# A change to a kernel

A Trainium2 kernel in raw Bass. Each change is traced through the code before it is run; then its result is given, and at the end why.

## The kernel

This version passes the check below. Parts that the changes do not touch are left out, as marked.

~~~python
from contextlib import ExitStack
import concourse.bass as bass
from concourse import mybir
ALU = mybir.AluOpType
ACT = mybir.ActivationFunctionType
AX = mybir.AxisListType
F32 = mybir.dt.float32
BF16 = mybir.dt.bfloat16
I32 = mybir.dt.int32
P = 128
SEQS, LENGTH, D = 8, 1024, 128
DI, NST, RANK, TAPS = 256, 16, 64, 4
HEADS, HD, EXPERTS, DF = 4, 32, 8, 512
EPS = 1e-5
HALF = 512
# ... lines 16 to 22 left out
def mamba(nc, sem, carrier, banks, sel, ident, half_neg, x, w_in_t, per_channel, w_x_t, w_dt_t, w_out_t, x1, late_loads, s_late):
    ctx = ExitStack()
    def sb(name, shape, dt=F32):
        return ctx.enter_context(nc.sbuf_tensor(name, shape, dt))
    with ctx:
# ... lines 28 to 71 left out
        on = sb("on", [P, TT, D])
# ... lines 73 to 137 left out
        def _(sp):
            for dst, src in ((w_in[:, :], w_in_t),
# ... lines 140 to 144 left out
                sp.dma_start(dst, src).then_inc(s_w, 16)
            def load_x(f):
                sp.dma_start(xin[:, :, :], x_t[bass.ds(f, 1)].rearrange("o p t d -> (o p) t d")).then_inc(s_xin, 16)
            def store_x1(t):
                for j in range(TT):
                    sp.dma_start(x1_t[bass.ds(t, 1), j].rearrange("o a l d -> (o a) l d"),
                                 x1t[:, j, :]).then_inc(s_x1st, 16)
            def step(g):
                if not isinstance(g, int) or g + 2 < STEPS:
                    sp.wait_ge(s_xn, g + 2)
                    load_x(g + 2)
                if isinstance(g, int) and g == 0:
                    for dst, src in late_loads:
                        sp.dma_start(dst, src).then_inc(s_late, 16)
                else:
                    sp.wait_ge(s_x1, g)
                    store_x1(g - 1)
                sp.dma_start(xres[:, :, :], x_t[bass.ds(g, 1)].rearrange("o p t d -> (o p) t d")).then_inc(s_xres, 16)
            load_x(0)
            sp.wait_ge(s_xn, 1)
            load_x(1)
            step(0)
            with sp.Fori(1, STEPS - 2) as g:
                step(g)
            step(STEPS - 2)
            step(STEPS - 1)
# ... lines 171 to 176 stand in the diff
                pe.wait_ge(s_xn, f + 1)
                if not isinstance(f, int) or f >= 1:
                    pe.wait_ge(s_sp, 2 * f)
                for t in range(TT):
                    mm = pe.transpose(m1[:, t * P:(t + 1) * P], xn[:, t, :], ident[:, :])
# ... lines 182 to 209 left out
            def spread(g, n):
# ... lines 211 to 217 left out
                pe.matmul(ps_b[n % 2][:, :], sel[:, n, :], rhs, start=True, stop=True).then_inc(s_brep, 1)
                if not early:
                    pe.wait_ge(s_cs, k - 1)
                pe.matmul(ps_c[n % 2][:, :], sel[:, NST + n, :], rhs, start=True, stop=True).then_inc(s_crep, 1)
# ... lines 222 to 271 left out
        def _(act):
            def f_xnT(f):
# ... lines 274 to 276 left out
                act.activation(xnT[:, :], m1[:, :], ACT.Copy).then_inc(s_xnT, 1)
            def f_xcp(f, c):
# ... lines 279 to 282 left out
                act.activation(xcp[:, c, TAPS - 1:], m1[:, :], ACT.Copy).then_inc(s_xcp, 1)
# ... lines 284 to 301 left out
            def f_split(f):
# ... lines 303 to 306 left out
                act.activation(bcf[0:32, :], m1[0:32, :], ACT.Copy).then_inc(s_hi, 1)
                if not isinstance(f, int) or f >= 1:
                    act.wait_ge(s_dt, 2 * f)
                act.activation(dlow[64:128, :], m1[64:128, :], ACT.Copy).then_inc(s_dlow, 1)
            def f_mid(f):
# ... lines 312 to 315 left out
                act.activation(mid0[:, :], res1[:, :], ACT.Copy).then_inc(s_mid, 1)
                act.activation(bcf[32:64, :], res1[:, :], ACT.Copy).then_inc(s_mid, 1)
# ... lines 318 to 338 left out
            def c_copy(g, n):
# ... lines 340 to 343 left out
                act.activation(crep[:, n % RING, :], ps_c[n % 2][:, :], ACT.Copy).then_inc(s_cs, 1)
# ... lines 345 to 366 left out
            act.activation(aneg[:, :, :], aneg[:, :, :], ACT.Copy, scale=-1.0).then_inc(s_aneg, 1)
# ... lines 368 to 374 left out
        def _(dve):
            def norm_stats(src, st, mean_var, s_bn, s_var, var_eps, count):
# ... lines 377 to 380 left out
                dve.sem_inc(carrier, 1)
# ... lines 382 to 386 left out
                dve.tensor_scalar(var_eps[:, :], mean_var[:, :, 1], EPS, None, ALU.add).then_inc(s_var, 1)
# ... lines 388 to 409 left out
            def f_tap(f, k):
                for c in range(CH):
# ... lines 412 to 415 left out
                    dve.scalar_tensor_tensor(out=cacc[:, c, :], in0=xcp[:, c, k:k + HALF], scalar=cw[:, c, k:k + 1],
                                             in1=cacc[:, c, :], op0=ALU.mult, op1=ALU.add).then_inc(s_tap, 1)
            def f_res(f):
# ... lines 419 to 423 left out
                dve.tensor_tensor(res1[:, :], m1[0:32, :], bcf[0:32, :], ALU.subtract).then_inc(s_res, 1)
            def f_lo(f):
                bcf = bcs[:, parity(f), :]
                dve.wait_ge(s_mid, 2 * f + 2)
                dve.tensor_tensor(bcf[64:96, :], res1[:, :], mid0[:, :], ALU.subtract).then_inc(s_bcs, 1)
            def f_delta(f):
# ... lines 430 to 433 left out
                dve.tensor_tensor(delta[:, parity(f), :, :], sp_abs[:, :, :], sp_relu[:, :, :], ALU.add).then_inc(s_delta, 1)
            def make_bx(g, n):
# ... lines 436 to 442 left out
                dve.tensor_tensor(bx[:, n % 2, :, :], u[:, parity(g), :, :], b, ALU.mult).then_inc(s_bx, 1)
            def scan(g, n):
# ... lines 445 to 450 left out
                for c in range(CH):
                    dve.tensor_tensor_scan(hbuf[:, n % RING, c, :], abuf[:, n % RING, c, :], bx[:, n % 2, c, :],
                                           hstate[:, bass.ds(g * (NST * CH) + n * CH + c, 1)],
                                           ALU.mult, ALU.add).then_inc(s_scan, 1)
# ... lines 455 to 459 left out
            def t_skip(t):
# ... lines 461 to 463 left out
                for c in range(CH):
                    dve.scalar_tensor_tensor(out=yd[:, c, :], in0=xc[:, parity(t), c, :], scalar=dpw[:, c:c + 1],
                                             in1=ps_y[c][:, :], op0=ALU.mult, op1=ALU.add).then_inc(s_yd, 1)
            def t_gate(t):
# ... lines 468 to 470 left out
                dve.tensor_tensor(yg[:, :, :], yd[:, :, :], zs[:, parity(t), :, :], ALU.mult).then_inc(s_yg, 1)
# ... lines 472 to 513 left out
            dve.memset(ccarry[:, 0:SEQS, :, :], 0.0).then_inc(s_consts, 1)
# ... lines 515 to 527 left out
        def _(pool):
            pool.memset(sel[:, :, :], 0.0).then_inc(s_sel0, 1)
            pool.memset(ident[:, :], 0.0).then_inc(s_sel0, 1)
# ... lines 531 to 533 left out
            for part in range(3):
# ... lines 535 to 537 left out
                pool.wait_ge(s_sel0, 3 + part)
            pool.sem_inc(s_sel, 1)
            def f_rstd(f):
                pool.wait_ge(s_fvar, f + 1)
                pool.tensor_tensor(rstd[:, :], vare[:, :], half_neg[:, :], ALU.pow).then_inc(s_frstd, 1)
            def f_u(f):
# ... lines 544 to 546 left out
                pool.tensor_tensor(u[:, parity(f), :, :], delta[:, parity(f), :, :], xc[:, parity(f), :, :], ALU.mult).then_inc(s_u, 1)
            def product(g, n):
# ... lines 549 to 554 left out
                pool.tensor_tensor(cm[:, n % RING, :, :], hbuf[:, n % RING, :, :], c, ALU.mult).then_inc(s_cm, 1)
            def t_rstd(t):
                pool.wait_ge(s_tvar, t + 1)
                pool.tensor_tensor(trstd[:, :], tvare[:, :], half_neg[:, :], ALU.pow).then_inc(s_trstd, 1)
            def t_add(t):
# ... lines 560 to 563 left out
                pool.tensor_tensor(x1t[:, :, :], on[:, :, :], xres[:, :, :], ALU.add).then_inc(s_x1, 1)
# ... lines 565 to 586 left out
POS = 16
CAP = SEQS * LENGTH + P
ROW = 2 * D + 1
QUADS = 18
TILES = 4 * QUADS
SCALE = HD ** -0.5
MASKED = -1e30
def attention(nc, sem, carrier, banks, ident, half_neg, w, shared, x1, routed):
    ctx = ExitStack()
    def sb(name, shape, dt=F32):
        return ctx.enter_context(nc.sbuf_tensor(name, shape, dt))
    with ctx:
        ps_s, ps_t, ps_o, ps_ot = banks[0:2], banks[2], banks[3], banks[4]
# ... lines 600 to 602 left out
        before = sb("before", [P, P], BF16)
# ... lines 604 to 626 left out
        rstd1 = sb("b_rstd1", [P, GT])
# ... lines 628 to 643 left out
        more = sb("more", [P, EXPERTS, SEQS * LENGTH // P])
        tiles = sb("tiles", [P, EXPERTS])
        tend = sb("tend", [P, EXPERTS])
        onesr = sb("onesr", [P, EXPERTS])
        full = sb("full", [P, TILES, EXPERTS])
        part = sb("part", [P, TILES, EXPERTS])
        te = sb("te", [P, TILES])
# ... lines 651 to 656 stand in the diff
        names = """masks_cleared masks_made kz_cleared xg_loaded0 xg_loaded1 b_stats b_variance b_rstd b_normed b_transposed
            xT_copied q_projected k_projected q_copied k_copied v_projected v_copied xb_ready scores max_found max_subtracted
# ... lines 659 to 665 stand in the diff
            return (j if isinstance(j, int) else j.guaranteed_mod_val) % 2
        def loads(j):
            return 8 * (j - parity(j)) + 16
        def past(j, n):
            if isinstance(j, int):
                return j >= n
            assert j.min_val >= n, "peel more groups"
            return True
# ... lines 674 to 683 left out
        def has(j):
            return not isinstance(j, int) or 0 <= j < GROUPS
        def lagged(part, j, i, lag):
            j, i = (j, i - lag) if i >= lag else (j - 1, i - lag + GT)
            if has(j):
                part(j, i)
        block = ctx.enter_context(nc.Block())
        @block.sync
        def _(sp):
            def load_x(j):
                if past(j, 2):
                    sp.wait_ge(S["b_normed"], j - 1)
                    sp.sem_inc(carrier, 1)
                    sp.wait_ge(S["b_stats"], 2 * (j - 1))
                    sp.sem_inc(carrier, 1)
                sp.dma_start(xg[:, parity(j), :, :], x1_g[bass.ds(j, 1)].rearrange("o p w d -> (o p) w d"))\
                  .then_inc(S[f"xg_loaded{parity(j)}"], 16)
            def load_pk(j):
                if past(j, 2):
                    sp.wait_ge(S[f"rows_scattered{parity(j)}"], 8 * GT * (j - parity(j)))
                    sp.sem_inc(carrier, 1)
# ... lines 705 to 713 left out
        def _(pe):
            def b_transpose(j):
# ... lines 716 to 718 left out
                if past(j, 4):
                    pe.wait_ge(S["yT_copied"], j - 3)
# ... lines 721 to 723 left out
            def project_q(j):
                pe.wait_ge(S["xT_copied"], j + 1)
                pe.matmul(ps_a[:, :], w["wqk"][:, 0:D], xT[:, :], start=True, stop=True).then_inc(S["q_projected"], 1)
            def project_k(j):
                pe.wait_ge(S["q_copied"], j + 1)
                pe.matmul(ps_a[:, :], w["wqk"][:, D:2 * D], xT[:, :], start=True, stop=True)\
                  .then_inc(S["k_projected"], 1)
# ... lines 731 to 765 left out
            def turn_o(j, i):
# ... lines 767 to 772 left out
            def project_o(j, i):
                pe.wait_ge(S["oT_copied"], j * GT + i + 1)
                if i == 0 and past(j, 1):
# ... lines 776 to 778 left out
            def turn_y(j):
                pe.wait_ge(S["y_ready"], j + 1)
                pe.wait_ge(S["v_copied"], at_most(j + 4, GROUPS))
                for w_ in range(GT):
                    mm = pe.transpose(ps_a[:, w_ * P:(w_ + 1) * P], pk[:, parity(j), w_, 0:D], ident[:, :])
                mm.then_inc(S["y_transposed"], 1)
            def logits(j):
                pe.wait_ge(S["yT_copied"], j + 1)
                if past(j, 1):
# ... lines 788 to 792 left out
            def ranks(j):
                pe.wait_ge(S["cum_ready"], j + 1)
                pe.matmul(ps_l[:, 64:64 + GT * EXPERTS], before[:, :], hot_h[:, :, :], start=True, stop=False)
                pe.matmul(ps_l[:, 64:64 + GT * EXPERTS], ones[:, :], cum_h[:, :, :], start=False, stop=True)\
# ... lines 797 to 804 stand in the diff
                        turn_y(j - 3)
                    if s == 1 and has(j - 3):
# ... lines 807 to 822 stand in the diff
            pe.wait_ge(S["dest_ready"], GROUPS)
            pe.matmul(ps_l[:, 0:EXPERTS], ones[:, :], cum_h[:, 0, :], start=True, stop=True)\
              .then_inc(S["counts_ready"], 1)
        @block.scalar
        def _(act):
            def copy_xT(j):
                act.wait_ge(S["b_transposed"], j + 1)
                if past(j, 1):
                    act.wait_ge(S["v_projected"], j)
                act.activation(xT[:, :], ps_a[:, :], ACT.Copy).then_inc(S["xT_copied"], 1)
            def copy_q(j):
                act.wait_ge(S["q_projected"], j + 1)
                if past(j, 2):
                    act.wait_ge(S["scores"], GT * (j - 1))
                act.activation(qT[:, parity(j), :], ps_a[:, :], ACT.Identity, bias=w["bqk"][:, 0:1])\
                   .then_inc(S["q_copied"], 1)
# ... lines 839 to 851 left out
            def copy_pT(j, i):
# ... lines 853 to 856 left out
                act.activation(pT[:, i % 2, :, :], ps_t[:, :].rearrange("p (h q) -> p h q", h=HEADS), ACT.Copy)\
                   .then_inc(S["pT_copied"], 1)
            def copy_oT(j, i):
# ... lines 860 to 863 left out
                act.activation(oT[:, i % 2, :], ps_ot[:, 0:P], ACT.Copy).then_inc(S["oT_copied"], 1)
            def copy_yT(j):
                act.wait_ge(S["y_transposed"], j + 1)
                if past(j, 1):
                    act.wait_ge(S["logits_ready"], j)
# ... lines 869 to 884 stand in the diff
            run_slots(slot, act)
        @block.vector
        def _(dve):
            def stats(src, st, mean_var, s_bn, s_var, var_eps, j):
# ... lines 889 to 892 left out
                dve.sem_inc(carrier, 1)
# ... lines 894 to 897 left out
                dve.tensor_scalar(var_eps[:, :], mean_var[:, :, 1], EPS, None, ALU.add).then_inc(s_var, 1)
# ... lines 899 to 901 left out
            def b_norm(j):
                dve.wait_ge(S["b_rstd"], j + 1)
                if past(j, 2):
                    dve.wait_ge(S["b_transposed"], j - 1)
                    dve.wait_ge(S["xb_ready"], j - 1)
                for t in range(GT):
                    i = dve.tensor_scalar(xn[:, parity(j), t, :], xg[:, parity(j), t, :], mv[:, t, 0:1],
                                          rstd[:, t:t + 1], ALU.subtract, ALU.mult)
                i.then_inc(S["b_normed"], 1)
            def copy_v(j):
# ... lines 912 to 915 left out
                dve.tensor_tensor(va[:, parity(j), :, :, 0:HD],
                                  ps_a[:, :].rearrange("p (w h e) -> p w h e", w=GT, h=HEADS),
                                  bias.broadcast_to([P, GT, HEADS, HD]), ALU.add).then_inc(S["v_copied"], 1)
            def less_max(j, i):
# ... lines 920 to 926 left out
                dve.tensor_tensor(sub[:, i % 2, :, :], sc, mx[:, i % 2, :].unsqueeze(2).broadcast_to([P, HEADS, P]),
                                  ALU.subtract).then_inc(S["max_subtracted"], 1)
# ... lines 929 to 939 left out
            def residual(j):
# ... lines 941 to 944 left out
                dve.tensor_tensor(r1[:, :, :], ps_p[:, :].rearrange("p (w d) -> p w d", w=GT), xb[:, parity(j), :, :],
                                  ALU.add).then_inc(S["r1_ready"], 1)
# ... lines 947 to 956 left out
            def choose(j):
                lg = ps_l[:, 0:GT * EXPERTS].rearrange("p (w e) -> p w e", w=GT)
                chain, c = S["route_chain"], 5
# ... lines 960 to 962 left out
                dve.tensor_reduce(lmax[:, :], lg, AX.X, ALU.max).then_inc(chain, 1)
                dve.wait_ge(chain, c * j + 1)
                dve.tensor_tensor(eq[:, :, :], lg, lmax[:, :].unsqueeze(2).broadcast_to([P, GT, EXPERTS]), ALU.is_equal)\
                   .then_inc(chain, 1)
                dve.wait_ge(chain, c * j + 2)
                order = shared["order"][:, :].unsqueeze(1).broadcast_to([P, GT, EXPERTS])
                dve.tensor_tensor(eqr[:, :, :], eq[:, :, :], order, ALU.mult).then_inc(chain, 1)
                dve.wait_ge(chain, c * j + 3)
                dve.tensor_reduce(rmax[:, :], eqr[:, :, :], AX.X, ALU.max).then_inc(chain, 1)
                dve.wait_ge(chain, c * j + 4)
                dve.tensor_tensor(hot[:, :, :], eqr[:, :, :], rmax[:, :].unsqueeze(2).broadcast_to([P, GT, EXPERTS]),
                                  ALU.is_equal).then_inc(chain, 1)
                dve.wait_ge(chain, c * j + 5)
# ... lines 976 to 987 left out
            def place(j):
# ... lines 989 to 995 left out
                dve.tensor_tensor(pose[:, :, :], pose[:, :, :], hot[:, :, :], ALU.mult).then_inc(S["row_ids"], 1)
                dve.wait_ge(S["row_ids"], 5 * j + 2)
                dve.tensor_reduce(dest[:, :], pose[:, :, :], AX.X, ALU.add).then_inc(S["row_ids"], 1)
                dve.wait_ge(S["row_ids"], 5 * j + 3)
                if past(j, 2):
                    dve.wait_ge(S[f"rows_scattered{parity(j)}"], 8 * GT * (j - parity(j)))
                dve.tensor_copy(desti[:, parity(j), :], dest[:, :]).then_inc(S["row_ids"], 1)
                dve.tensor_copy(pk[:, parity(j), :, 2 * D].bitcast(I32), shared["ids"][:, bass.ds(j * GT, GT)])\
# ... lines 1004 to 1006 left out
            def slot(j):
                for s in range(GT):
                    if has(j):
                        less_max(j, s)
                    if s == 0 and has(j + 1):
                        b_stats(j + 1)
                    if s == 0 and has(j - 2):
                        residual(j - 2)
                    if s == 1 and has(j + 1):
                        b_norm(j + 1)
                    if s == 1 and has(j - 3):
                        choose(j - 3)
                    if s == 2 and has(j - 2):
                        norm1(j - 2)
                    if s == 3 and has(j - 3):
                        place(j - 3)
# ... lines 1023 to 1028 stand in the diff
            dve.memset(kz[:, 1, :, :, :], 0.0).then_inc(S["kz_cleared"], 1)
            dve.wait_ge(S["kz_cleared"], 1)
            run_slots(slot, dve)
            chain = S["table_chain"]
            steps = [0]
            def link(i):
                steps[0] += 1
                i.then_inc(chain, 1)
                dve.wait_ge(chain, steps[0])
# ... lines 1038 to 1041 left out
            dve.wait_ge(S["counts_ready"], 1)
            link(dve.tensor_copy(cnt[:, :], ps_l[:, 0:EXPERTS]))
            link(dve.tensor_tensor(padf[:, 0:EXPERTS], cnt[:, :], shared["pad"][:, 0:EXPERTS], ALU.add))
            link(dve.tensor_copy(padf[:, EXPERTS:], shared["pad"][:, EXPERTS:EXPERTS + 1]))
            dve.tensor_copy(padi[:, :], padf[:, :]).then_inc(S["pad_indices"], 1)
            n128 = SEQS * LENGTH // P
            link(dve.tensor_tensor(more[:, :, :], cnt[:, :].unsqueeze(2).broadcast_to([P, EXPERTS, n128]),
                                   shared["multiples"][:, :].unsqueeze(1).broadcast_to([P, EXPERTS, n128]), ALU.is_gt))
            link(dve.tensor_reduce(tiles[:, :], more[:, :, :], AX.X, ALU.add))
            link(dve.tensor_tensor_scan(tend[:, :], onesr[:, :], tiles[:, :], 0.0, ALU.mult, ALU.add))
            index = shared["index"][:, :].unsqueeze(2).broadcast_to([P, TILES, EXPERTS])
            link(dve.tensor_tensor(full[:, :, :], tend[:, :].unsqueeze(1).broadcast_to([P, TILES, EXPERTS]), index,
                                   ALU.is_le))
            link(dve.tensor_reduce(te[:, :], full[:, :, :], AX.X, ALU.add))
            link(dve.tensor_tensor(part[:, :, :], full[:, :, :],
                                   tiles[:, :].unsqueeze(1).broadcast_to([P, TILES, EXPERTS]), ALU.mult))
            link(dve.tensor_reduce(tfirst[:, :], part[:, :, :], AX.X, ALU.add))
            link(dve.tensor_tensor(trow[:, :], shared["index"][:, :], tfirst[:, :], ALU.subtract))
            link(dve.tensor_scalar(live[:, :], te[:, :], float(EXPERTS), float(P), ALU.is_lt, ALU.mult))
            link(dve.tensor_tensor(trow[:, :], trow[:, :], live[:, :], ALU.mult))
            link(dve.scalar_tensor_tensor(out=trow[:, :], in0=te[:, :], scalar=float(CAP), in1=trow[:, :],
                                          op0=ALU.mult, op1=ALU.add))
# ... lines 1064 to 1069 stand in the diff
            pool.memset(mask_r[:, :, :], MASKED).then_inc(S["masks_cleared"], 1)
            pool.memset(before[:, :], 1.0).then_inc(S["masks_cleared"], 1)
            pool.memset(ones[:, :], 1.0).then_inc(S["masks_made"], 1)
            pool.wait_ge(S["masks_cleared"], 3)
            v = mask_l[:, :].rearrange("p (a l) -> p a l", l=POS)
# ... lines 1075 to 1082 left out
            pool.memset(padrow[:, 0:2 * D], 0.0).then_inc(S["pad_row"], 1)
            pool.tensor_copy(padrow[:, 2 * D:].bitcast(I32), shared["ids"][:, GT * GROUPS:]).then_inc(S["pad_row"], 1)
            def root(out, var_eps, s_var, s_out, j):
                pool.wait_ge(s_var, j + 1)
                pool.tensor_tensor(out[:, :], var_eps[:, :], half_neg[:, :], ALU.pow).then_inc(s_out, 1)
            def row(i):
                return w["rows"][:, i, :].unsqueeze(1).broadcast_to([P, GT, D])
            def with_bias(j):
                pool.wait_ge(S["b_normed"], j + 1)
                if past(j, 2):
                    pool.wait_ge(S["r1_ready"], j - 1)
                pool.tensor_tensor(xb[:, parity(j), :, :], xn[:, parity(j), :, :], row(1), ALU.add)\
                    .then_inc(S["xb_ready"], 1)
            def scale_y(j):
# ... lines 1097 to 1099 left out
                pool.tensor_tensor(yg[:, :, :], yn[:, :, :], row(2), ALU.mult).then_inc(S["y_scaled"], 1)
# ... lines 1101 to 1103 left out
                pool.tensor_tensor(pk[:, parity(j), :, 0:D], yg[:, :, :], row(3), ALU.add).then_inc(S["y_ready"], 1)
            def scatter(j):
                pool.wait_ge(S["dest_ready"], j + 1)
                pool.wait_ge(S[f"pk_x1_loaded{parity(j)}"], loads(j))
                pool.wait_ge(S["y_ready"], j + 1)
                pool.sem_inc(carrier, 1)
                for t in range(GT):
                    pool.indirect_dma_start(
                        out=routed[:, :], out_offset=bass.IndirectOffsetOnAxis(ap=desti[:, parity(j), t:t + 1], axis=0),
                        in_=pk[:, parity(j), t, :], in_offset=None).then_inc(S[f"rows_scattered{parity(j)}"], 16)
            def slot(j):
                if has(j + 1):
                    root(rstd, vare, S["b_variance"], S["b_rstd"], j + 1)
                if has(j - 2):
                    root(rstd1, vare1, S["r1_variance"], S["r1_rstd"], j - 2)
                if has(j):
                    with_bias(j)
                if has(j - 2):
                    scale_y(j - 2)
                if has(j - 3):
                    scatter(j - 3)
            run_slots(slot, pool)
            pool.wait_ge(S["pad_indices"], 1)
            pool.wait_ge(S["pad_row"], 2)
            for e in range(EXPERTS + 1):
                pool.indirect_dma_start(
                    out=routed[:, :], out_offset=bass.IndirectOffsetOnAxis(ap=padi[:, e:e + 1], axis=0),
                    in_=padrow[:, :], in_offset=None).then_inc(S["pad_scattered"], 16)
# ... lines 1132 to 1138 stand in the diff
        return ctx.enter_context(nc.sbuf_tensor(name, shape, dt))
    with ctx:
        ps_yt, ps_h, ps_t, ps_f = banks[0:2], banks[2:4], banks[4:6], banks[6:8]
        rows = sb("rows", [P, SLOTS, 4, ROW])
# ... lines 1143 to 1152 stand in the diff
        z3 = sb("z3", [P, 4, D])
        z4 = sb("z4", [P, 4, D])
        res = sb("res", [P, 2, 4, D])
        stat = [sb(f"d_stat{i}", [P, 4, 6]) for i in range(2)]
# ... lines 1157 to 1165 stand in the diff
                return q % n
            assert q.out_of_modulus % n == 0
            return q.guaranteed_mod_val % n
        def past(q, n):
            if isinstance(q, int):
                return q >= n
            assert q.min_val >= n, "peel more quads"
            return True
        def run_slots(slot, engine):
            for q in range(SLOTS):
                slot(q)
# ... lines 1177 to 1183 stand in the diff
            if isinstance(q, int) and not 0 <= q < QUADS:
                return None
            return q, i
        block = ctx.enter_context(nc.Block())
        @block.sync
# ... lines 1189 to 1195 stand in the diff
                                          max_val=EXPERTS * CAP)
                    sp.dma_start(rows[:, fixed(q, SLOTS), i, :], routed[bass.ds(first, P), :])\
                      .then_inc(S[f"rows_loaded{fixed(q, SLOTS)}"], 16)
# ... lines 1199 to 1208 stand in the diff
                tile = q * 4 + i
                if i == 0:
                    s = fixed(q, SLOTS)
                    pe.wait_ge(S[f"rows_loaded{s}"], (q - s) // SLOTS * 64 + 64)
                if not isinstance(q, int) or tile >= 2:
                    pe.wait_ge(S["yT_copied"], tile - 1)
                pe.transpose(ps_yt[i % 2][:, 0:P], rows[:, fixed(q, SLOTS), i, 0:D], ident[:, :])\
                  .then_inc(S["y_transposed"], 1)
            def expert_of(tile):
                return pe.value_load(shared["tile_expert"][0:1, bass.ds(tile, 1)], min_val=0, max_val=EXPERTS - 1)
            def hidden(q, i):
# ... lines 1220 to 1223 left out
                pe.matmul(ps_h[i % 2][:, :], sel[:, bass.ds(e, 1), :].rearrange("p o m -> p (o m)"), bparts[:, 0:DF],
                          start=True, stop=False)
                pe.wait_ge(S["yT_copied"], tile + 1)
                pe.matmul(ps_h[i % 2][:, :], yT[:, i % 2, :], w["w1"][:, bass.ds(e, 1), :].rearrange("p o f -> p (o f)"),
                          start=False, stop=True).then_inc(S["hidden_summed"], 1)
            def turn_h(q, i):
                tile = q * 4 + i
                pe.wait_ge(S["hidden_ready"], tile + 1)
                if not isinstance(q, int) or tile >= 2:
                    pe.wait_ge(S["hT_copied"], tile - 1)
                for k in range(DF // P):
                    mm = pe.transpose(ps_t[i % 2][:, k * P:(k + 1) * P], hid[:, i % 2, k * P:(k + 1) * P], ident[:, :])
                mm.then_inc(S["hidden_transposed"], 1)
            def outward(q, i):
                tile = q * 4 + i
                e = expert_of(tile)
                if i == 0 and past(q, 2):
                    pe.wait_ge(S["z0_ready"], q - 1)
                dst = ps_f[fixed(q, 2)][:, i * D:(i + 1) * D]
                pe.matmul(dst, sel[:, bass.ds(e, 1), :].rearrange("p o m -> p (o m)"), bparts[:, DF:], start=True,
                          stop=False)
                pe.wait_ge(S["hT_copied"], tile + 1)
                for k in range(DF // P):
                    mm = pe.matmul(dst, hT[:, i % 2, k, :],
                                   w["w2"][:, bass.ds(e, 1), k, :].rearrange("p o d -> p (o d)"),
                                   start=False, stop=k == DF // P - 1)
                mm.then_inc(S["expert_summed"], 1)
            def slot(q):
                for i in range(4):
                    for lag, part in enumerate((turn_y, hidden, turn_h, outward)):
# ... lines 1254 to 1261 stand in the diff
            def copy_yT(q, i):
                tile = q * 4 + i
                act.wait_ge(S["y_transposed"], tile + 1)
                if not isinstance(q, int) or tile >= 2:
                    act.wait_ge(S["hidden_summed"], tile - 1)
                act.activation(yT[:, i % 2, :], ps_yt[i % 2][:, 0:P], ACT.Copy).then_inc(S["yT_copied"], 1)
            def relu(q, i):
                tile = q * 4 + i
                act.wait_ge(S["hidden_summed"], tile + 1)
# ... lines 1271 to 1306 stand in the diff
                    i = dve.bn_stats(stat[n][:, t, :], src[:, t, :])
                i.then_inc(s_bn, 1)
                dve.wait_ge(s_bn, 2 * q + 1)
                dve.sem_inc(carrier, 1)
                for t in range(4):
# ... lines 1312 to 1314 left out
                dve.tensor_scalar(vare[n][:, :], mv[n][:, :, 1], EPS, None, ALU.add).then_inc(S[f"variance{n}"], 1)
            def norm(dst, src, n, q, done):
                dve.wait_ge(S[f"rstd{n}"], q + 1)
                for t in range(4):
                    i = dve.tensor_scalar(dst[:, t, :], src[:, t, :], mv[n][:, t, 0:1], rstd[n][:, t:t + 1],
                                          ALU.subtract, ALU.mult)
                i.then_inc(S[done], 1)
            def add_y(q):
                dve.wait_ge(S["expert_summed"], 4 * (q + 1))
                if past(q, 1):
                    dve.wait_ge(S["z1_ready"], q)
                dve.tensor_tensor(z0[:, :, :], ps_f[fixed(q, 2)][:, :].rearrange("p (t d) -> p t d", t=4),
                                  rows[:, fixed(q, SLOTS), :, 0:D], ALU.add).then_inc(S["z0_ready"], 1)
                dve.wait_ge(S["z0_ready"], q + 1)
                stats(z0, 0, q)
            def norm2(q):
# ... lines 1331 to 1336 stand in the diff
            def norm3(q):
                if past(q, 1):
                    dve.wait_ge(S["res_ready"], q)
                norm(z4, z3, 1, q, "z4_ready")
            def quad(q):
# ... lines 1342 to 1398 stand in the diff
def build(nc, x, w_in_t, per_channel, w_x_t, w_dt_t, w_out_t, wqkv_t, bqk, wo_t, wg_t, rows, biases, w1, w2,
          consts, ids, out):
    x1 = nc.dram_tensor("x1_rows", [SEQS * LENGTH, D], F32, kind="Internal").ap()
    routed = nc.dram_tensor("routed", [EXPERTS * CAP + P, ROW], F32, kind="Internal").ap()
    with ExitStack() as ctx:
        def sb(name, shape, dt=F32):
            return ctx.enter_context(nc.sbuf_tensor(name, shape, dt))
        def sem(name):
            return ctx.enter_context(nc.semaphore(name))
        banks = [ctx.enter_context(nc.psum_tensor(f"bank{i}", [P, 512], F32)) for i in range(8)]
        sel = sb("sel", [96, 2 * NST, P], BF16)
        ident = sb("ident", [P, P])
# ... lines 1411 to 1417 stand in the diff
                         "tile_expert": sb("tile_expert", [1, TILES], I32)}
        for name, n in TABLE:
            shared[name] = table[:, at:at + n]
# ... lines 1421 to 1434 stand in the diff
    import numpy as np
    import concourse.bacc as bacc
    from concourse.bass_utils import run_bass_kernel_spmd
    a = {k: np.asarray(v) for k, v in inputs.items()}
# ... lines 1439 to 1443 left out
    cols = {"order": np.tile(EXPERTS - np.arange(EXPERTS), (P, 1)),
            "region": np.tile(CAP * np.arange(EXPERTS), (P, 1)),
            "pad": p[:, None] + CAP * np.arange(EXPERTS + 1)[None, :],
            "multiples": np.tile(P * np.arange(SEQS * LENGTH // P), (P, 1)),
            "index": np.tile(np.arange(TILES), (P, 1))}
    consts = np.concatenate([cols[name] for name, _ in TABLE], 1).astype(np.float32)
    tile, half = np.divmod(np.arange(GROUPS * GT), 2)
    ids = (p[:, None] // POS) * LENGTH + p[:, None] % POS + half[None, :] * HALF + tile[None, :] * POS
    ids = np.concatenate([ids, np.full((P, 1), 1 << 20)], 1).astype(np.int32)
    arrays = {
        "x": a["L0_attn_x"].reshape(SEQS, 2, HALF, D).transpose(1, 0, 2, 3).reshape(-1, D),
# ... lines 1455 to 1477 left out
~~~

## The check

Each version is built for the chip and then run in the instruction-level simulator with its race detector on. The run must end, and the outputs must be finite and agree with the reference within bounds. A version can fail by a data race, a semaphore race, a deadlock, NaN or inf, wrong values, a read of memory that it has not written, or a refusal by the build. The simulator fills memory that was never written with NaN and refuses most reads of bytes that still belong to an earlier tile.

## Change 1, to the kernel above

~~~diff
--- before.py
+++ after.py
@@ -171,6 +171,7 @@
             sp.wait_ge(s_x1, STEPS)
             store_x1(STEPS - 1)
             sp.wait_ge(s_x1st, 16 * TT * STEPS)
+            sp.wait_ge(s_late, 16 * len(late_loads))
         @block.tensor
         def _(pe):
             def f_transpose(f):
@@ -651,6 +652,8 @@
         tfirst = sb("tfirst", [P, TILES])
         trow = sb("trow", [P, TILES])
         live = sb("live", [P, TILES])
+        bres = sb("bias_residual", [EXPERTS, DF + D])
+        bmid = sb("bias_mid", [EXPERTS, DF + D], BF16)
         padrow = sb("padrow", [P, ROW])
         padi = sb("padi", [P, EXPERTS + 1], I32)
         padf = sb("padf", [P, EXPERTS + 1])
@@ -659,7 +662,7 @@
             probs_ready probs_transposed pT_copied values_summed sums_inverted o_ready o_transposed oT_copied
             attn_projected r1_ready r1_stats r1_variance r1_rstd r1_normed y_scaled y_ready pk_x1_loaded0 pk_x1_loaded1 y_transposed
             yT_copied logits_ready route_chain one_hot cum_ready ranks_counted dest_ready row_ids rows_scattered0 rows_scattered1
-            counts_ready table_chain pad_indices pad_row pad_scattered"""
+            counts_ready bias_chain table_chain pad_indices pad_row pad_scattered"""
         S = {n: sem("B_" + n) for n in names.split()}
         x1_g = x1.rearrange("(j w p) d -> j p w d", w=GT, p=P)
         def parity(j):
@@ -797,8 +800,6 @@
                   .then_inc(S["ranks_counted"], 1)
             def slot(j):
                 for s in range(GT):
-                    if s == 2 and has(j + 1):
-                        project_q(j + 1)
                     if has(j):
                         scores(j, s)
                     if s == 0 and has(j - 3):
@@ -807,16 +808,18 @@
                         logits(j - 3)
                     lagged(turn_probs, j, s, 1)
                     if s == 2 and has(j + 1):
-                        project_k(j + 1)
+                        project_q(j + 1)
                     if s == 2 and has(j - 3):
                         ranks(j - 3)
                     lagged(sum_values, j, s, 2)
+                    lagged(turn_o, j, s, 3)
+                    lagged(project_o, j, s, 4)
                     if s == 3 and has(j + 1):
                         project_v(j + 1)
-                    lagged(turn_o, j, s, 3)
-                    lagged(project_o, j, s, 4)
                     if s == 1 and has(j + 1):
                         b_transpose(j + 1)
+                    if s == 2 and has(j + 1):
+                        project_k(j + 1)
             pe.wait_ge(S["masks_made"], 4)
             run_slots(slot, pe)
             pe.wait_ge(S["cum_ready"], GROUPS + 1)
@@ -869,16 +872,16 @@
                 act.activation(yT[:, :], ps_a[:, :], ACT.Copy).then_inc(S["yT_copied"], 1)
             def slot(j):
                 for s in range(GT):
-                    if s == 2 and has(j + 1):
-                        copy_q(j + 1)
                     if has(j):
                         exponent(j, s)
                     if s == 0 and has(j - 3):
                         copy_yT(j - 3)
                     lagged(copy_pT, j, s, 1)
                     if s == 2 and has(j + 1):
+                        copy_q(j + 1)
+                    lagged(copy_oT, j, s, 3)
+                    if s == 2 and has(j + 1):
                         copy_k(j + 1)
-                    lagged(copy_oT, j, s, 3)
                     if s == 1 and has(j + 1):
                         copy_xT(j + 1)
             act.wait_ge(S["kz_cleared"], 1)
@@ -1023,6 +1026,8 @@
                     lagged(norm_o, j, s, 2)
                     if s == 3 and has(j + 1):
                         copy_v(j + 1)
+            dve.memset(w["bias_parts"][:, :], 0.0).then_inc(S["bias_chain"], 1)
+            dve.wait_ge(S["bias_chain"], 1)
             dve.memset(cum[:, 0, :], 0.0)
             dve.memset(va[:, :, :, :, HD:HD + 1], 1.0)
             dve.memset(kz[:, 0, :, :, :], 0.0)
@@ -1064,6 +1069,16 @@
             link(dve.tensor_copy(shared["tile_row"][:, :], trow[0:1, :]))
             link(dve.tensor_scalar(te[:, :], te[:, :], float(EXPERTS - 1), None, ALU.min))
             link(dve.tensor_copy(shared["tile_expert"][:, :], te[0:1, :]))
+            bf, bparts, chain = w["biases"], w["bias_parts"], S["bias_chain"]
+            dve.tensor_copy(bparts[0:EXPERTS, :], bf[:, :]).then_inc(chain, 1)
+            dve.wait_ge(chain, 2)
+            dve.tensor_tensor(bres[:, :], bf[:, :], bparts[0:EXPERTS, :], ALU.subtract).then_inc(chain, 1)
+            dve.wait_ge(chain, 3)
+            dve.tensor_copy(bmid[:, :], bres[:, :]).then_inc(chain, 1)
+            dve.tensor_copy(bparts[32:32 + EXPERTS, :], bres[:, :]).then_inc(chain, 1)
+            dve.wait_ge(chain, 5)
+            dve.tensor_tensor(bparts[64:64 + EXPERTS, :], bres[:, :], bmid[:, :], ALU.subtract).then_inc(chain, 1)
+            dve.wait_ge(chain, 6)
         @block.gpsimd
         def _(pool):
             pool.memset(mask_l[:, :], 0.0).then_inc(S["masks_cleared"], 1)
@@ -1132,7 +1147,7 @@
             pool.wait_ge(S["pad_scattered"], 16 * (EXPERTS + 1))
             for i in range(2):
                 pool.wait_ge(S[f"rows_scattered{i}"], 8 * GT * GROUPS)
-def experts(nc, sem, carrier, banks, sel, ident, half_neg, w, shared, s_late, n_late, routed, out):
+def experts(nc, sem, banks, sel, ident, half_neg, w, shared, carrier, routed, out):
     ctx = ExitStack()
     SLOTS = 4
     def sb(name, shape, dt=F32):
@@ -1143,10 +1158,7 @@
         yT = sb("d_yT", [P, 2, P])
         hid = sb("hid", [P, 2, DF])
         hT = sb("hT", [P, 2, DF // P, P])
-        bf = sb("bf", [96, DF + D])
-        bres = sb("bres", [EXPERTS, DF + D])
-        bmid = sb("bmid", [EXPERTS, DF + D], BF16)
-        bparts = sb("bparts", [96, DF + D], BF16)
+        bparts = w["bias_parts"]
         z0 = sb("z0", [P, 4, D])
         z1 = sb("z1", [P, 4, D])
         z2 = sb("z2", [P, 4, D])
@@ -1157,9 +1169,10 @@
         mv = [sb(f"d_mv{i}", [P, 4, 2]) for i in range(2)]
         vare = [sb(f"d_vare{i}", [P, 4]) for i in range(2)]
         rstd = [sb(f"d_rstd{i}", [P, 4]) for i in range(2)]
-        names = """bias_loaded bias_cleared bias_chain bias_split rows_loaded0 rows_loaded1 rows_loaded2 rows_loaded3 y_transposed yT_copied hidden_summed
+        names = """rows_loaded0 rows_loaded1 rows_loaded2 rows_loaded3 y_transposed yT_copied hidden_summed
             hidden_ready hidden_transposed hT_copied expert_summed z0_ready stats0 stats1 variance0 variance1
-            rstd0 rstd1 z1_ready z2_ready z3_ready z4_ready res_ready out_scattered"""
+            rstd0 rstd1 z1_ready z2_ready z3_ready z4_ready res_ready
+            out_scattered0 out_scattered1"""
         S = {n: sem("D_" + n) for n in names.split()}
         def fixed(q, n):
             if isinstance(q, int):
@@ -1177,7 +1190,7 @@
             with engine.Fori(1, QUADS // SLOTS) as turn:
                 for i in range(SLOTS):
                     slot(turn * SLOTS + i)
-            for q in range(QUADS // SLOTS * SLOTS, QUADS + 2):
+            for q in range(QUADS // SLOTS * SLOTS, QUADS + 3):
                 slot(q)
         def lagged(q, i, lag):
             q, i = (q, i - lag) if i >= lag else (q - 1, i - lag + 4)
@@ -1189,7 +1202,8 @@
         def _(sp):
             def load(q):
                 if past(q, SLOTS):
-                    sp.wait_ge(S["out_scattered"], 64 * (q - SLOTS + 1))
+                    s = fixed(q, 2)
+                    sp.wait_ge(S[f"out_scattered{s}"], 32 * (q - s) - 64)
                     sp.sem_inc(carrier, 1)
                 for i in range(4):
                     first = sp.value_load(shared["tile_row"][0:1, bass.ds(q * 4 + i, 1)], min_val=0,
@@ -1199,10 +1213,10 @@
             def slot(q):
                 if not isinstance(q, int) or q + 1 < QUADS:
                     load(q + 1)
-            sp.dma_start(bf[0:EXPERTS, :], w["biases"]).then_inc(S["bias_loaded"], 16)
             load(0)
             run_slots(slot, sp)
-            sp.wait_ge(S["out_scattered"], 64 * QUADS)
+            for s in range(2):
+                sp.wait_ge(S[f"out_scattered{s}"], 32 * QUADS)
         @block.tensor
         def _(pe):
             def turn_y(q, i):
@@ -1254,8 +1268,6 @@
                         at = lagged(q, i, lag)
                         if at:
                             part(*at)
-            pe.wait_ge(S["bias_split"], 1)
-            pe.wait_ge(s_late, 16 * n_late)
             run_slots(slot, pe)
         @block.scalar
         def _(act):
@@ -1271,36 +1283,22 @@
                 if not isinstance(q, int) or tile >= 2:
                     act.wait_ge(S["hidden_transposed"], tile - 1)
                 act.activation(hid[:, i % 2, :], ps_h[i % 2][:, :], ACT.Relu).then_inc(S["hidden_ready"], 1)
+            def copy_hT(q, i):
+                tile = q * 4 + i
+                act.wait_ge(S["hidden_transposed"], tile + 1)
+                if not isinstance(q, int) or tile >= 2:
+                    act.wait_ge(S["expert_summed"], tile - 1)
+                act.activation(hT[:, i % 2, :, :], ps_t[i % 2][:, :].rearrange("p (k t) -> p k t", t=P), ACT.Copy)\
+                   .then_inc(S["hT_copied"], 1)
             def slot(q):
                 for i in range(4):
-                    for lag, part in ((0, copy_yT), (1, relu)):
+                    for lag, part in ((0, copy_yT), (1, relu), (2, copy_hT)):
                         at = lagged(q, i, lag)
                         if at:
                             part(*at)
             run_slots(slot, act)
         @block.vector
         def _(dve):
-            def split_biases():
-                chain = S["bias_chain"]
-                dve.memset(bparts[:, :], 0.0).then_inc(S["bias_cleared"], 1)
-                dve.wait_ge(S["bias_cleared"], 1)
-                dve.wait_ge(S["bias_loaded"], 16)
-                dve.tensor_copy(bparts[0:EXPERTS, :], bf[0:EXPERTS, :]).then_inc(chain, 1)
-                dve.wait_ge(chain, 1)
-                dve.tensor_tensor(bres[:, :], bf[0:EXPERTS, :], bparts[0:EXPERTS, :], ALU.subtract).then_inc(chain, 1)
-                dve.wait_ge(chain, 2)
-                dve.tensor_copy(bmid[:, :], bres[:, :]).then_inc(chain, 1)
-                dve.tensor_copy(bparts[32:32 + EXPERTS, :], bres[:, :]).then_inc(chain, 1)
-                dve.wait_ge(chain, 4)
-                dve.tensor_tensor(bparts[64:64 + EXPERTS, :], bres[:, :], bmid[:, :], ALU.subtract)\
-                   .then_inc(S["bias_split"], 1)
-            def copy_hT(q, i):
-                tile = q * 4 + i
-                dve.wait_ge(S["hidden_transposed"], tile + 1)
-                if not isinstance(q, int) or tile >= 2:
-                    dve.wait_ge(S["expert_summed"], tile - 1)
-                dve.tensor_copy(hT[:, i % 2, :, :], ps_t[i % 2][:, :].rearrange("p (k t) -> p k t", t=P))\
-                   .then_inc(S["hT_copied"], 1)
             def stats(src, n, q):
                 s_bn = S[f"stats{n}"]
                 for t in range(4):
@@ -1331,6 +1329,17 @@
                 if past(q, 1):
                     dve.wait_ge(S["z2_ready"], q)
                 norm(z1, z0, 0, q, "z1_ready")
+            def row(i):
+                return w["rows"][:, i, :].unsqueeze(1).broadcast_to([P, 4, D])
+            def affine(q):
+                dve.wait_ge(S["z1_ready"], q + 1)
+                if past(q, 1):
+                    dve.wait_ge(S["z3_ready"], q)
+                dve.tensor_tensor(z2[:, :, :], z1[:, :, :], row(4), ALU.mult).then_inc(S["z2_ready"], 1)
+                dve.wait_ge(S["z2_ready"], q + 1)
+                if past(q, 1):
+                    dve.wait_ge(S["z4_ready"], q)
+                dve.tensor_tensor(z3[:, :, :], z2[:, :, :], row(5), ALU.add).then_inc(S["z3_ready"], 1)
             def stats2(q):
                 dve.wait_ge(S["z3_ready"], q + 1)
                 stats(z3, 1, q)
@@ -1342,57 +1351,47 @@
                 return not isinstance(q, int) or 0 <= q < QUADS
             def slot(q):
                 for i in range(4):
-                    at = lagged(q, i, 2)
-                    if at:
-                        copy_hT(*at)
-                    if i == 3 and quad(q - 1):
-                        add_y(q - 1)
                     if i == 0 and quad(q - 2):
                         norm2(q - 2)
+                        affine(q - 2)
                     if i == 1 and quad(q - 2):
                         stats2(q - 2)
                     if i == 2 and quad(q - 2):
                         norm3(q - 2)
-            split_biases()
+                    if i == 3 and quad(q - 1):
+                        add_y(q - 1)
             run_slots(slot, dve)
         @block.gpsimd
         def _(pool):
             def root(n, q):
                 pool.wait_ge(S[f"variance{n}"], q + 1)
                 pool.tensor_tensor(rstd[n][:, :], vare[n][:, :], half_neg[:, :], ALU.pow).then_inc(S[f"rstd{n}"], 1)
-            def affine(q):
-                def row(i):
-                    return w["rows"][:, i, :].unsqueeze(1).broadcast_to([P, 4, D])
-                pool.wait_ge(S["z1_ready"], q + 1)
-                if past(q, 1):
-                    pool.wait_ge(S["z3_ready"], q)
-                pool.tensor_tensor(z2[:, :, :], z1[:, :, :], row(4), ALU.mult).then_inc(S["z2_ready"], 1)
-                pool.wait_ge(S["z2_ready"], q + 1)
-                if past(q, 1):
-                    pool.wait_ge(S["z4_ready"], q)
-                pool.tensor_tensor(z3[:, :, :], z2[:, :, :], row(5), ALU.add).then_inc(S["z3_ready"], 1)
-            def finish(q):
+            def add_x1(q):
                 par = fixed(q, SLOTS)
                 pool.wait_ge(S["z4_ready"], q + 1)
-                if past(q, 1):
-                    pool.wait_ge(S["out_scattered"], 64 * q)
-                pool.tensor_tensor(res[:, 0, :, :], z4[:, :, :], rows[:, par, :, D:2 * D], ALU.add)\
+                if past(q, 2):
+                    s = fixed(q, 2)
+                    pool.wait_ge(S[f"out_scattered{s}"], 32 * (q - s))
+                pool.tensor_tensor(res[:, fixed(q, 2), :, :], z4[:, :, :], rows[:, par, :, D:2 * D], ALU.add)\
                     .then_inc(S["res_ready"], 1)
+            def scatter(q):
+                par = fixed(q, SLOTS)
                 pool.wait_ge(S["res_ready"], q + 1)
                 pool.sem_inc(carrier, 1)
                 for i in range(4):
                     pool.indirect_dma_start(
                         out=out[:, :],
                         out_offset=bass.IndirectOffsetOnAxis(ap=rows[:, par, i, 2 * D:].bitcast(I32), axis=0),
-                        in_=res[:, 0, i, :], in_offset=None, bounds_check=SEQS * LENGTH - 1, oob_is_err=False)\
-                        .then_inc(S["out_scattered"], 16)
+                        in_=res[:, fixed(q, 2), i, :], in_offset=None, bounds_check=SEQS * LENGTH - 1,
+                        oob_is_err=False).then_inc(S[f"out_scattered{fixed(q, 2)}"], 16)
             def quad(q):
                 return not isinstance(q, int) or 0 <= q < QUADS
             def slot(q):
+                if quad(q - 3):
+                    scatter(q - 3)
                 if quad(q - 2):
-                    affine(q - 2)
                     root(1, q - 2)
-                    finish(q - 2)
+                    add_x1(q - 2)
                 if quad(q - 1):
                     root(0, q - 1)
             run_slots(slot, pool)
@@ -1411,7 +1410,8 @@
         half_neg = sb("half_neg", [P, 4])
         w = {"wqk": sb("w_qkv", [P, 3 * D]), "bqk": sb("b_qk", [P, 2]), "wo": sb("w_o", [P, D]),
              "wg": sb("w_g", [P, EXPERTS]), "rows": sb("row_params", [P, 6, D]),
-             "w1": sb("w_1", [P, EXPERTS, DF]), "w2": sb("w_2", [P, EXPERTS, DF // P, D]), "biases": biases}
+             "w1": sb("w_1", [P, EXPERTS, DF]), "w2": sb("w_2", [P, EXPERTS, DF // P, D]),
+             "biases": sb("biases", [EXPERTS, DF + D]), "bias_parts": sb("bias_parts", [96, DF + D], BF16)}
         table = sb("table", [P, consts.shape[1]])
         idt = sb("idt", [P, ids.shape[1]], I32)
         at, shared = 0, {"ids": idt, "tile_row": sb("tile_row", [1, TILES], I32),
@@ -1421,14 +1421,14 @@
             at += n
         late = [(w["wqk"][:, :], wqkv_t), (w["bqk"][:, :], bqk), (w["wo"][:, :], wo_t), (w["wg"][:, :], wg_t),
                 (w["rows"][:, :, :].rearrange("p i d -> p (i d)"), rows.partition_broadcast(P)),
-                (table[:, :], consts), (idt[:, :], ids),
+                (table[:, :], consts), (idt[:, :], ids), (w["biases"][:, :], biases),
                 (w["w1"][:, :, :], w1.rearrange("e p f -> p e f")),
                 (w["w2"][:, :, :, :], w2.rearrange("e (k p) d -> p e k d", p=P))]
         carrier = sem("waits_carried")
         s_late = sem("late_weights_loaded")
         mamba(nc, sem, carrier, banks, sel, ident, half_neg, x, w_in_t, per_channel, w_x_t, w_dt_t, w_out_t, x1, late, s_late)
         attention(nc, sem, carrier, banks, ident, half_neg, w, shared, x1, routed)
-        experts(nc, sem, carrier, banks, sel, ident, half_neg, w, shared, s_late, len(late), routed, out)
+        experts(nc, sem, banks, sel, ident, half_neg, w, shared, carrier, routed, out)
 TABLE = (("order", EXPERTS), ("region", EXPERTS), ("pad", EXPERTS + 1), ("multiples", SEQS * LENGTH // P),
          ("index", TILES))
 def kernel(**inputs):
~~~

### Trace

1. Hunks in order.
- `mamba` SP: a last wait on `s_late` for `16 * len(late_loads)`.
- `attention` SBUF: `bres` [8, 640] F32 and `bmid` [8, 640] BF16; semaphore `bias_chain`.
- `attention` PE slot: `project_q`, `project_k` and `project_v` move; they use `ps_a`.
- `attention` ACT slot: `copy_q` goes after `copy_pT`, `copy_k` after `copy_oT`.
- `attention` DVE: a memset of `bias_parts` at the start, the bias split at the end.
- `experts`: new signature; `bparts = w["bias_parts"]`; bias semaphores removed; `out_scattered0/1` replace `out_scattered`.
- `run_slots` ends at `QUADS + 3`; SP waits per parity; PE loses two waits.
- `copy_hT` moves from DVE to ACT; `affine` from Pool to DVE; `finish` becomes `add_x1` and `scatter`, with `res` on two slots.
- `build`: SBUF tensors `biases` and `bias_parts`, one more late load, new call.

2. Late loads. The list now holds 10 DMAs, and 10 increments of 16 give 160, which is `16 * len(late_loads)`. SP issues them in `step(0)`, before the wait. The removed `pe.wait_ge(s_late, 16 * n_late)` stood two blocks later, so every reader of `w1`, `w2` and `biases` now comes after a full-count wait in an earlier block. The Trainium skill's DMA page says that only the full count means landed; the wait asks for exactly that.

3. Bias split. Who writes `bparts` before PE reads it in `experts`? The memset of all 96 partitions brings `bias_chain` to 1 and is waited on. The copy into 0:8 gives 2, `bres` gives 3, `bmid` and `bparts[32:40]` give 4 and 5, and the last subtraction gives 6. The waits are 2, 3, 5, 6, each after its producers. Both inputs of each subtraction start at partition 0, so the Vector page's rule on two SBUF inputs in different quadrants is not touched. `biases` is [8, 640], as the old `bf[0:EXPERTS, :]` was. Zero rows 8–31, 40–63 and 72–95 remain from the memset.

4. Does rebinding `chain` break `link`? `link` reads `chain` when called, and the rebinding stands after the last `link(...)` on `tile_expert`. No call follows; `choose` has its own local. The table increments keep their semaphore.

5. Attention PE at j, s=2: `scores(j,2)`, `turn_probs(j,1)`, `project_q(j+1)`, `ranks(j-3)`, `sum_values(j,0)`, `turn_o(j-1,3)`, `project_o(j-1,2)`, `project_k(j+1)`.
ACT at s=2: `exponent(j,2)`, `copy_pT(j,1)`, `copy_q(j+1)`, `copy_oT(j-1,3)`, `copy_k(j+1)`.
- `project_q` needs `xT_copied` j+2, from ACT at the end of s=1.
- `copy_oT(j-1,3)` needs `turn_o(j-1,3)`, which PE issues before it waits in `project_k`.
- `project_k` needs `q_copied` j+2, produced earlier on ACT.
- `project_o(j-1,2)` needs the copy made at s=1.
No circle forms.

6. Is `ps_a` written while it is read? `project_q` follows `xT_copied`, and `project_k` follows `q_copied`. The body of `project_v` is left out, but it remains after `project_k` in issue order. At s=3 it stands behind `turn_o(j,0)`, whose input DVE's `norm_o(j,0)` makes at s=2, and `project_o(j-1,3)`, whose `copy_oT` ran at s=2. DVE's `copy_v` comes after `norm_o(j,1)`, fed by `sum_values(j,1)` ahead of `turn_o`. `turn_y(j-3)` at s=0 still asks for `v_copied` j+1. One user at a time holds the bank.

7. ACT in experts, by tile step T: `copy_yT(T)`, `relu(T-1)`, `copy_hT(T-2)`. PE: `turn_y(T)`, `hidden(T-1)`, `turn_h(T-2)`, `outward(T-3)`. `copy_hT(T-2)` waits `hidden_transposed` T-1, from PE step T, which needs `relu(T-2)` of ACT step T-1. It also waits `expert_summed` T-3, from PE step T-1. `outward(T-3)` needs `hT_copied` T-2, from ACT step T-1. At T=2 the guard on tile 0 skips the buffer wait, and `hT` slot 0 is fresh. `turn_h(T-2)` writes bank 4 or 5 after `hT_copied` T-3, so the copy of tile T-4 has ended; no collision. The last is T=73, q=18, i=1: `copy_hT` of tile 71; `outward` of 71 runs at T=74.

8. Range of quads. Peeled 0–3, loop turns 1–3 for 4–15, then 16–20. `scatter(q-3)` covers 0 at q=3 and 17 at q=20. `add_x1(q-2)` in the loop has minimum 2, so `past(q, 2)` passes its assertion. `load(q+1)` has minimum 5 against 4.

9. Values of `out_scattered{s}`. After quad k the semaphore is 32(k-s)+64. `add_x1(q)` needs quad q-2 finished: 32(q-s). For q=2 that is 64, for q=5 128, for q=17 512. `load(q)` needs quad q-4: 32(q-s)-64; q=4 gives 64, q=9 gives 192, q=17 gives 448. The end is 9 quads per parity, 576 = 32*18.
Can another quad's increments meet the SP wait early? Quad q-2 is scattered only after `add_x1(q-2)` waited 32(q-2-s), the full count of q-4. So one quad per parity is in flight, and the SP threshold cannot be filled by a later one.

10. `load(q)` overwrites the slot of q-4. Its scatter DMA reads indices and is complete; `add_x1`, `add_y` and PE's `turn_y` precede that scatter through `res_ready`, `z4_ready`, `z0_ready` and `expert_summed`. All readers have ended.

11. DVE chain. `affine(q)` waits `z1_ready` q+1, `z3_ready` q for `z2`, then `z2_ready` q+1, and `z4_ready` q for `z3`. `norm3(q-1)` was issued one slot earlier, so DVE does not wait on its own future. `norm2(q)` waits `z2_ready` q before `z1` is rewritten. `mv[1]` is rewritten by `stats2(q)` after `z4_ready` q. `rstd[1]` is rewritten by Pool only after `variance1` q+1, later still.

12. Circle between DVE and Pool? Pool slot q: `scatter(q-3)`, `root(1,q-2)`, `add_x1(q-2)`, `root(0,q-1)`. DVE slot q: `norm2(q-2)` uses `root(0,q-2)` from Pool slot q-1; `stats2` feeds `root(1)`, then `norm3` feeds `add_x1`, then `add_y(q-1)` feeds `root(0,q-1)`. The orders agree. `norm3(q-2)` asks `res_ready` q-2, from Pool slot q-1. SP's `load(q+1)` needs `scatter(q-3)`, whose inputs need only quads already loaded.

13. Could scatters of adjacent quads, now unordered, clash in `out`? Each real row has one id, and padding ids of 1<<20 exceed `bounds_check`. The four scatters inside one quad name different rows, and so do those of two quads.

14. Legality and space. Pool touches no PSUM; ACT reads `ps_t` and writes F32 SBUF. `mamba` grows 3840 bytes per partition, `attention` 7680, `experts` shrinks. The totals cannot be formed, because most allocations are left out. Semaphores fall by two. Call and signature of `experts` agree in order. Whether an input tensor is also named `biases` is left out.

15. Weighing: no printed line leads to a fault. The riskiest new access is `load(q)` refilling a `rows` slot against split scatter counts, closed by `pool.wait_ge(S[f"out_scattered{s}"], 32 * (q - s))` together with SP's threshold. What remains is unseen space. The forecast is a pass.

Verdict before the run: it passes the check (chance of passing: 85 in 100).

### Result

The version passed the check.

## Why change 1 passed

A near version failed with a semaphore race:

~~~text
SemaphoreRace: The program ends on core 0 but no engine of the core is ordered after these semaphore increments. Wait for each on core 0 before the program ends (a plain Pool drain also waits for Pool's own DMAs):
  semaphore $101 late_weights_loaded: SP (I-70) (incremented it to 128), SP (I-71) (incremented it to 144), SP (I-72) (incremented it to 160)
~~~

From that version to this one:

~~~diff
--- before.py
+++ after.py
@@ -172,4 +172,5 @@
             store_x1(STEPS - 1)
             sp.wait_ge(s_x1st, 16 * TT * STEPS)
+            sp.wait_ge(s_late, 16 * len(late_loads))
         @block.tensor
         def _(pe):
~~~

The place where this could most easily have broken is the completion of the late loads. The passing kernel waited for them in `experts` with `pe.wait_ge(s_late, 16 * n_late)`. The change deletes that wait and the arguments `s_late, n_late`, and adds `(w["biases"][:, :], biases)` to `late`, which makes ten DMAs.

Its replacement is `sp.wait_ge(s_late, 16 * len(late_loads))` at the end of SP's work in `mamba`: 10 × 16 = 160.

The near version differs only by lacking that line. Its message says that no engine is ordered after `late_weights_loaded` being incremented to 128, 144 and 160. By the order of `late`, these are the eighth to tenth loads: likely `biases`, `w1` and `w2`. The deciding rule comes from the message: some engine of the core must be ordered after each DMA increment before the program ends.

The same line also covers the data of these loads. The DMA skill page says that only the full count means the data has landed. DVE reads `bf` in `attention`, and PE reads `w1` and `w2` in `experts`, both after `mamba`. The near message reports no data race.

On a chip. No chip run of this version is shown, and a pass in the simulator leaves that open.

The trace in hindsight. The forecast was right. Step 2 decided it: it counted ten loads, 160, and tied the new SP wait to the deleted PE wait. It argued from the readers of the weights and did not name the program-end rule that the near version's message states.

The recount of steps 8, 9 and 14 agrees: quads 16 to 20 after the loop, 576 per parity at the end, 3840 and 7680 bytes, two semaphores fewer.

Step 6 leaned on left-out bodies such as `project_v`. Step 13 leaned on index data that is only partly printed. The pass settles, for the simulator, the doubts left in step 14 about SBUF space and the `biases` input.

To carry over. When a change deletes the wait on a DMA semaphore or lengthens the list of loads that increments it, check that the first reader is still ordered after the loads have landed, and that some engine of the core is ordered after each of their increments before the program ends.
